# A change to a kernel

A Trainium2 kernel in raw Bass. Each change is traced through the code before it is run; then its result is given, and at the end why.

## The inputs

From the reference program:

~~~python
kernel_name = 'mk_decoder_postln_d1_seqx_r8_b4ac10'
~~~

The reference program's inputs, by name, type and shape:

~~~text
x: float32 [32, 128, 128]
ctx_1024: float32 [32, 128, 128]
L0_attn_weight: float32 [2048, 128]
L0_xattn_Wq: float32 [128, 128]
L0_xattn_bq: float32 [128]
L0_xattn_Wk: float32 [128, 128]
L0_xattn_bk: float32 [128]
L0_xattn_Wv: float32 [128, 128]
L0_xattn_bv: float32 [128]
L0_xattn_Wo: float32 [128, 128]
L0_xattn_bo: float32 [128]
L0_ffn_wqkv: float32 [2, 128, 1536]
L0_ffn_q_scale: float32 [2, 64]
L0_ffn_k_scale: float32 [2, 64]
L0_ffn_wo: float32 [2, 512, 128]
L0_ffn_ln_g: float32 [2, 128]
L0_ffn_ln_b: float32 [2, 128]
L0_ffn_w1: float32 [2, 128, 682]
L0_ffn_b1: float32 [2, 682]
L0_ffn_w2: float32 [2, 341, 128]
L0_ffn_b2: float32 [2, 128]
~~~

## The kernel

This version passes the check below. Parts that the changes do not touch are left out, as marked.

~~~python
from contextlib import ExitStack
import numpy as np
import concourse.bass as bass
from concourse import mybir
F32 = mybir.dt.float32
BF16 = mybir.dt.bfloat16
ALU = mybir.AluOpType
ACT = mybir.ActivationFunctionType
AX = mybir.AxisListType
T = 128
D = 128
H = 16
HD = D // H
GH = 4
G = H // GH
LH = 8
LD = 64
INNER = LH * LD
HID = 341
FC = (114, 114, 113)
FO = (0, 114, 228)
WINDOW = 64
EPS = 1e-5
MASKED = -1e30
STEP = 16
MLP_LAG = 2 * STEP
LETTERS = ("ADMO", "BENP")
SKEW = {"S": 1, "C": 2, "A": 3, "D": 3, "M": 3, "O": 4, "B": 4, "E": 4, "N": 5, "P": 5}
Z_LAG = tuple(STEP * (SKEW[letter] - SKEW["S"]) for letter in "AB")
SETS = ((0, 3), (3, 3), (6, 3), (9, 3), (12, 3), (15, 1))
SET_UP = (2, 2, 2, 2, 2, 6)
C_ID = 0
C_HOT = C_ID + 128
C_ROW = C_HOT + GH
C_FIRST = C_ROW + GH
C_SHIFT = C_FIRST
C_MASKN = C_SHIFT + 128
C_BAND = C_MASKN + 256
C_OWN = C_BAND + 128
C_COS = C_OWN + GH * 128
C_SIN = C_COS + 2 * LD
C_END = C_SIN + 2 * LD
ORDER_TENSOR = (
    "ONOAAONABSPPBABPZSZBCSAAZCSDSCZSCBBSCSECSDDSSDCSDEEMCCECME")
ORDER_VECTOR = (
    "NNNONOAAAAAPBBBPSSABSBOSCCCDDCCDDCCBDSSSEDESESESSSSESESSDMPSMMCPCSMCCESC")
ORDER_SCALAR = (
    "KOAANBSAPBASZZBBCAAZSYCSSDZDSSBBDCDECEDDCEEDCCEEEM")
ORDER_GPSIMD = (
    "NNSBASAAAABABBBBDDCEEMPMSCO")
def shape_constants():
    c = np.zeros((128, C_END), np.float32)
    p = np.arange(128)
    c[:, C_ID:C_ID + 128] = np.eye(128)
    c[:, C_SHIFT:C_SHIFT + 128] = np.eye(128, k=1)
    i, j = p[:, None], p[None, :]
    allowed = (j <= i) & (j >= i - WINDOW)
    band = np.abs(i - j) <= WINDOW
    for half in range(2):
        rows = p % 64 + 64 * half
        c[:, C_MASKN + 128 * half:C_MASKN + 128 * half + 128] = np.where(allowed[rows], 0.0, MASKED)
        cols = slice(64 - 64 * half, 128 - 64 * half)
        c[:, C_BAND + 64 * half:C_BAND + 64 * half + 64] = np.where(band[rows][:, cols], 0.0, MASKED)
    c[:, C_HOT:C_HOT + GH] = p[:, None] % 32 == np.arange(GH)
    c[:, C_ROW:C_ROW + GH] = (p[:, None] // HD) % GH == np.arange(GH)
    for n in range(GH):
        c[:, C_OWN + 128 * n:C_OWN + 128 * (n + 1)] = (p // HD) % GH == n
    half = np.arange(0, LD, 2, dtype=np.float32)
    inv = np.float32(1.0) / np.float32(10000.0) ** (half / np.float32(LD))
    t = np.arange(T, dtype=np.float32)
    freq = t[:, None] * inv[None, :]
    freq = np.concatenate([freq, freq], axis=-1)
    base = (half + np.float32(0.4 * LD)) / np.float32(1.4 * LD)
    power = (t - T // 2) / np.float32(WINDOW // 2)
    scale = base[None, :] ** power[:, None]
    scale = np.concatenate([scale, scale], axis=-1)
    sign = np.where(np.arange(LD) < LD // 2, -1.0, 1.0).astype(np.float32)
# ... lines 78 to 82 left out
    return c
def again(v):
    return not (isinstance(v, int) and v == 0)
def behind(v, back):
    return not isinstance(v, int) or v > back
def weave(order, parts):
    for letter in order:
        if letter in parts:
            next(parts[letter], None)
    for letter, part in parts.items():
        assert next(part, "end") == "end", (letter, "has steps that the order does not place")
class Stage:
    pass
def decoder_kernel(nc, x, ctx_in, consts, w_heads, wqT, bq, wkT, bk, wvT, bv, woT, bo,
                   wqkv, q_scale, k_scale, wo, ln_g, ln_b, w1, b1, w2, b2, out):
    B = x.shape[0]
    LAST = 5
    x_rows = x.rearrange("b t d -> (b t) d")
    ctx_rows = ctx_in.rearrange("b t d -> (b t) d")
    out_rows = out.rearrange("b t d -> (b t) d")
    with ExitStack() as ctx:
        def sb(name, shape, dt=F32):
            return ctx.enter_context(nc.sbuf_tensor(name, shape, dt))
        def sem(name):
            return ctx.enter_context(nc.semaphore(name))
        con = sb("con", [128, C_END])
        ident = con[:, C_ID:C_ID + 128]
        shift_m = con[:, C_SHIFT:C_SHIFT + 128]
        head_rows = con[:, C_ROW:C_ROW + GH].unsqueeze(2).to_broadcast([128, GH, 128])
        own = con[:, C_OWN:C_OWN + GH * 128].rearrange("p (j c) -> p j c", j=GH)
        ident_b = sb("ident_b", [128, 128], BF16)
        mask_n = [sb(f"mask_n{half}", [128, GH, 128], BF16) for half in range(2)]
        mask_w = [sb(f"mask_w{half}", [128, GH, 64], BF16) for half in range(2)]
        hot_b = sb("hot_b", [128, GH, 128], BF16)
        half_neg = sb("half_neg", [128, H])
        warm = sb("warm", [128, 2])
        wz = sb("wz", [128, H * 128])
        wq_s, wk_s, wv_s, wo_s = (sb(n, [128, 128]) for n in ("wq_s", "wk_s", "wv_s", "wo_s"))
        bv_r, bo_r = (sb(n, [128, 128]) for n in ("bv_r", "bo_r"))
        bq_c, bk_c = (sb(n, [128, 1]) for n in ("bq_c", "bk_c"))
        wqkv_s = [sb(f"wqkv_s{l}", [128, 3 * INNER]) for l in range(2)]
        wo3_s = [sb(f"wo3_s{l}", [128, LH // 2, 128]) for l in range(2)]
        w1_r = [sb(f"w1_r{l}", [128, 2 * HID]) for l in range(2)]
# ... lines 126 to 141 left out
        prep_v = sem("prepared_by_vector")
# ... lines 143 to 145 left out
        def stage(name):
            s = Stage()
            s.ps = ctx.enter_context(nc.psum_tensor(f"{name}_ps", [128, 1024], F32))
            s.b0, s.b1 = s.ps[:, 0:512], s.ps[:, 512:1024]
            s.xT_psum = sem(f"{name}_xT_psum")
            s.xT_ready = sem(f"{name}_xT_ready")
            s.scores_n_psum = sem(f"{name}_scores_n_psum")
            s.max_done = sem(f"{name}_max_done")
            s.scores_t_psum = sem(f"{name}_scores_t_psum")
            s.exp_done = sem(f"{name}_exp_done")
            s.resid = sem(f"{name}_resid")
            return s
        def norm_signals(s, name):
            s.moments = sem(f"{name}_moments")
            s.rstd = sem(f"{name}_rstd")
            s.normed = sem(f"{name}_normed")
        def local_signals(s, name):
# ... lines 163 to 174 left out
            s.qT_ready = sem(f"{name}_qT_ready")
            s.kT_psum = sem(f"{name}_kT_psum")
            s.kT_ready = sem(f"{name}_kT_ready")
            s.bias_ready = sem(f"{name}_bias_ready")
            s.inverse = sem(f"{name}_inverse")
            s.weights = sem(f"{name}_weights")
            s.eT_psum = sem(f"{name}_eT_psum")
            s.eT_ready = sem(f"{name}_eT_ready")
            s.av_psum = sem(f"{name}_av_psum")
            s.oT_ready = sem(f"{name}_oT_ready")
            s.proj_psum = sem(f"{name}_proj_psum")
            s.mid_done = sem(f"{name}_mid_done")
            s.mid_bias = sem(f"{name}_mid_bias")
            s.mid_moments = sem(f"{name}_mid_moments")
            s.mid_rstd = sem(f"{name}_mid_rstd")
            s.shifted_psum = sem(f"{name}_shifted_psum")
            s.hT_psum = sem(f"{name}_hT_psum")
            s.hT_ready = sem(f"{name}_hT_ready")
            s.hnorm = sem(f"{name}_hnorm")
            s.mlp_in_psum = sem(f"{name}_mlp_in_psum")
            s.gelu_done = sem(f"{name}_gelu_done")
            s.hid_done = sem(f"{name}_hid_done")
            s.mlp_psum = sem(f"{name}_mlp_psum")
        SELF, CROSS = stage("self"), stage("cross")
        LOC = [stage("local0"), stage("local1")]
        norm_signals(SELF, "self")
        norm_signals(CROSS, "cross")
        norm_signals(LOC[1], "local1")
        for l in range(2):
            local_signals(LOC[l], f"local{l}")
        SELF.z_psum = sem("self_z_psum")
# ... lines 206 to 227 left out
        LOC[0].kept = sem("local0_kept")
        LOC[1].base_bias = sem("local1_base_bias")
# ... lines 230 to 261 left out
        for l, s in enumerate(LOC):
# ... lines 263 to 270 left out
            s.sq = sb(f"{n}_sq", [128, 2, LH, LD])
            s.cosp = sb(f"{n}_cosp", [128, 2, LH, LD])
            s.k_hat_t = s.cosp[:, 0, :, :].rearrange("p h d -> p (h d)")
            s.q_hat = s.cosp[:, 1, :, :].rearrange("p h d -> p (h d)")
            s.sinp = sb(f"{n}_sinp", [128, 2, LH, LD])
            s.v = sb(f"{n}_v", [128, LH, LD])
            s.kT = sb(f"{n}_kT", [128, LH // 2, 128])
            s.qT = sb(f"{n}_qT", [128, LH // 2, 128])
            s.m = sb(f"{n}_m", [128, 2, LH // 2])
            s.bias = sb(f"{n}_bias", [128, 2, LH // 2])
            s.den = sb(f"{n}_den", [128, 2, LH // 2])
            s.rd = sb(f"{n}_rd", [128, 2, LH // 2])
            s.e = sb(f"{n}_e", [128, 2, LH // 2, 128])
            s.eT = sb(f"{n}_eT", [128, 2, LH // 2, 128])
            s.oT = sb(f"{n}_oT", [128, LH // 2, 128])
            s.mid = sb(f"{n}_mid", [128, 128])
            s.midb = sb(f"{n}_midb", [128, 128])
            s.hn = sb(f"{n}_hn", [128, 128])
            s.hT = sb(f"{n}_hT", [128, 128])
            s.gate = sb(f"{n}_gate", [128, 3, 128])
            s.hid = s.gate
            s.base = sb(f"{n}_base", [128, 128])
        LOC[0].keep = sb("local0_keep", [128, 128])
        LOC[1].out = sb("local1_out", [128, 128])
        block = ctx.enter_context(nc.Block())
        def loop(eng, iteration, prepare_local, before):
            fill = LAST + 1
            for n in range(fill):
                if n == before:
                    prepare_local()
                iteration(STEP * n)
            if B > fill:
                with eng.Fori(STEP * fill, STEP * B, STEP) as i:
                    iteration(i)
            for n in range(max(B, fill), B + LAST):
                iteration(STEP * n)
        def at(i, skew):
            if isinstance(i, int):
                v = i - STEP * skew
                return v if 0 <= v < STEP * B else None
            return i - STEP * skew if skew else i
        def lent(v):
            return min(v + MLP_LAG + STEP, STEP * B) if isinstance(v, int) else v + MLP_LAG + STEP
        def sample_rows(a, v):
            if isinstance(v, int):
                return a[v * (T // STEP):v * (T // STEP) + T, :]
            return a.rearrange("(b t) d -> b t d", t=T)[bass.ds(v // STEP, 1), :, :].rearrange("b t d -> (b t) d")
        SETUP = [
# ... lines 319 to 323 left out
        SETUP_LOCAL = []
# ... lines 325 to 330 left out
                (w2_s[l][0:FC[0], 0:2, :], w2[l][0:2 * FC[0], :].rearrange("(c p) n -> p c n", p=FC[0])),
                (w2_s[l][0:FC[2], 2, :], w2[l][2 * FC[0]:HID, :]),
            ]
            for half in range(2):
                for c in range(3):
                    lo = half * HID + FO[c]
                    SETUP_LOCAL.append((b1_r[l][0:FC[c], 3 * half + c:3 * half + c + 1],
                                        b1[l][lo:lo + FC[c]].rearrange("(p a) -> p a", a=1)))
            for k, s in enumerate((k_scale, q_scale)):
                SETUP_LOCAL.append((scale_r[l][:, k, :], s[l].partition_broadcast(128)))
                for a in range(2):
                    SETUP_LOCAL.append((scale_x[l][:, k, 32 * a:32 * a + 32],
                                        s[l][32 * (1 - a):32 * (1 - a) + 32].partition_broadcast(128)))
        LOADED = 16 * len(SETUP)
        LOCAL_LOADED = 16 * len(SETUP_LOCAL)
        PREP_V_FIXED = 8
        PREP_V_LOCAL = 14
        PREP_V_BIAS = 22
        N_PREP_P = 5
        def stages(eng, order, prepare_local, self_stage, cross_stage, attention_head, attention_tail, mlp_head, mlp_tail, self_values=None, gelu_table=None, exp_table=None):
            def iteration(i):
                parts = {}
                if at(i, SKEW["S"]) is not None:
                    parts["S"] = self_stage(at(i, SKEW["S"]))
                    if self_values is not None:
                        parts["Z"] = self_values(at(i, SKEW["S"]))
                if at(i, SKEW["C"]) is not None:
                    parts["C"] = cross_stage(at(i, SKEW["C"]))
                for l in range(2):
                    for letter, part in zip(LETTERS[l], (attention_head, attention_tail, mlp_head, mlp_tail)):
                        v = at(i, SKEW[letter])
                        if v is not None:
                            parts[letter] = part(l, v)
                if gelu_table is not None and (at(i, SKEW["O"]) is not None or at(i, SKEW["P"]) is not None):
                    parts["K"] = gelu_table()
                    parts["Y"] = exp_table()
                weave(order, parts)
            loop(eng, iteration, prepare_local, 3)
        @block.sync
        def _(sp):
            def prepare():
                for tile, source in SETUP:
                    sp.dma_start(tile, source).then_inc(loaded, 16)
            def prepare_local():
                for tile, source in SETUP_LOCAL:
                    sp.dma_start(tile, source).then_inc(local_loaded, 16)
            def iteration(i):
                v = at(i, 0)
                if v is not None:
                    if again(v):
                        sp.wait_ge(SELF.x_copied, v)
                    sp.dma_start(SELF.xin[:, :], sample_rows(x_rows, v)).then_inc(SELF.x_loaded, 16)
                    if not again(v):
                        sp.dma_start(con[:, 0:C_FIRST], consts[:, 0:C_FIRST]).then_inc(first_loaded, 16)
                        prepare()
                v = at(i, 1)
                if v is not None:
                    if again(v):
                        sp.wait_ge(CROSS.cT_psum, v)
                    sp.dma_start(CROSS.cin[:, :], sample_rows(ctx_rows, v)).then_inc(CROSS.c_loaded, 16)
                v = at(i, 5)
                if v is not None:
                    sp.wait_ge(LOC[1].normed, v + STEP)
                    sp.dma_start(sample_rows(out_rows, v), LOC[1].out[:, :]).then_inc(stored, 16)
            loop(nc.sync, iteration, prepare_local, 2)
            sp.wait_ge(stored, STEP * B)
        @block.tensor
        def _(pe):
            pe.wait_ge(first_loaded, 16)
            pe.wait_ge(prep_v, PREP_V_FIXED)
            def prepare_local():
                pe.wait_ge(local_loaded, LOCAL_LOADED)
                pe.wait_ge(SELF.z_ready, min(Z_LAG[0], STEP * B))
                for l in range(2):
                    for half in range(2):
                        for c in range(3):
                            lo = half * HID + FO[c]
                            last = nc.tensor.matmul(LOC[l].b0[0:FC[c], 3 * half + c:3 * half + c + 1],
                                                    w1_r[l][:, lo:lo + FC[c]], lb_c[l][:, :], start=True, stop=True)
                last.then_inc(prep_mm, 1)
                pe.wait_ge(prep_v, PREP_V_BIAS)
            def scores_bank(s, g):
                return s.odd if g % 2 else s.even
            def mask_band(s, pair, done):
                for g in pair:
                    r = 64 * (g % 2)
                    cells = scores_bank(s, g).rearrange("p (j t) -> p j t", j=GH)
                    for half in range(2):
                        last = nc.tensor.matmul(cells[64 * half:64 * half + 64, :, 64 - 64 * half:128 - 64 * half],
                                                ident_b[r:r + 64, r:r + 64], mask_w[half][r:r + 64, :, :],
                                                start=False, stop=True, skip_group_check=True)
                    last.then_inc(done, 4)
            def mask_local(s):
                for a, bank in enumerate((s.b0, s.b1)):
                    rows = slice(64 * a, 64 * a + 64)
                    for half in range(2):
                        last = nc.tensor.matmul(bank[64 * half:64 * half + 64, :], ident_b[rows, rows], mask_n[half][rows, :, :],
                                         start=False, stop=True, skip_group_check=True)
                    last.then_inc(s.scores_n_psum, 8)
            def head_scores(s, pair):
                for j in range(GH):
                    for g in pair:
                        rows = slice(32 * g, 32 * g + 32)
                        last = nc.tensor.matmul(scores_bank(s, g)[:, 128 * j:128 * j + 128], s.qmb[rows, j, :], s.kb[rows, :],
                                                start=(j == 0), stop=(j == GH - 1 and not s.windowed), skip_group_check=True)
                        if j == GH - 1 and not s.windowed:
                            last.then_inc(s.scores_n_psum, 4)
                if s.windowed:
                    mask_band(s, pair, s.scores_n_psum)
# ... lines 440 to 498 left out
            def self_values(v):
                s = SELF
                for g in range(G):
# ... lines 502 to 513 left out
                    nc.tensor.matmul(LOC[l].b1 if g % 2 else LOC[l].b0, s.kT[:, :], wz[:, 512 * g:512 * g + 512],
                                     start=True, stop=True).then_inc(s.z_psum, 4)
                    yield
            def cross_stage(v):
# ... lines 518 to 529 left out
                pe.wait_ge(s.xT_ready, v + STEP)
                nc.tensor.matmul(s.b0[:, 0:128], wk_s[:, :], s.xT[:, 0:128], start=True, stop=True).then_inc(s.k_psum, STEP)
                nc.tensor.matmul(s.b1[:, 0:128], wq_s[:, :], s.xT[:, 128:256], start=True, stop=True)
                nc.tensor.matmul(s.b1[:, 128:256], s.xT[:, 0:128], wv_s[:, :], start=True, stop=True).then_inc(s.qv_psum, STEP)
                yield
                yield from core16(s, v)
# ... lines 536 to 553 left out
            def z_gone(l, v, g):
                w = v + Z_LAG[l]
                if not isinstance(v, int) or w < STEP * B:
                    pe.wait_ge(SELF.z_ready, w + 4 * g + 4)
            def attention_head(l, v):
# ... lines 559 to 562 left out
                if again(v):
                    pe.wait_ge(s.mid_done, v)
                nc.tensor.transpose(s.b1[:, 0:128], s.x[:, :], ident).then_inc(s.xT_psum, STEP)
                yield
# ... lines 567 to 590 left out
            def attention_tail(l, v):
# ... lines 592 to 607 left out
                pe.wait_ge(s.eT_ready, v + STEP)
                for p in range(LH // 2):
                    for a in range(2):
                        last = nc.tensor.matmul(s.b0[64 * a:64 * a + 64, 128 * p:128 * p + 128], s.v[:, 2 * p + a, :],
                                                s.eT[:, a, p, :], start=True, stop=True)
                last.then_inc(s.av_psum, STEP)
                yield
                pe.wait_ge(s.oT_ready, v + STEP)
                for p in range(LH // 2):
                    last = nc.tensor.matmul(s.b1[:, 0:128], s.oT[:, p, :], wo3_s[l][:, p, :],
                                            start=(p == 0), stop=(p == LH // 2 - 1))
                last.then_inc(s.proj_psum, STEP)
                yield
            def mlp_head(l, v):
                s = LOC[l]
                pe.wait_ge(s.mid_done, v + STEP)
                if l == 0:
                    pe.wait_ge(SELF.acc, lent(v))
                else:
                    pe.wait_ge(CROSS.resid, lent(v))
                nc.tensor.matmul(s.m0[:, 0:64], shift_m, s.mid[:, 64:128], start=True, stop=True)\
                    .then_inc(s.shifted_psum, STEP)
                yield
                pe.wait_ge(s.hnorm, v + STEP)
                nc.tensor.transpose(s.m1[:, 0:128], s.hn[:, :], ident).then_inc(s.hT_psum, STEP)
                yield
            def mlp_tail(l, v):
                s = LOC[l]
                pe.wait_ge(s.hT_ready, v + STEP)
                for c in range(3):
                    lo = HID + FO[c]
                    last = nc.tensor.matmul(s.m0[0:FC[c], 128 * c:128 * c + 128], w1_s[l][:, lo:lo + FC[c]],
                                            s.hT[:, :], start=True, stop=True)
                last.then_inc(s.mlp_in_psum, 8)
                yield
                for c in range(3):
                    last = nc.tensor.matmul(s.m1[0:FC[c], 128 * c:128 * c + 128], w1_s[l][:, FO[c]:FO[c] + FC[c]],
                                            s.hT[:, :], start=True, stop=True)
                last.then_inc(s.mlp_in_psum, 8)
                yield
                pe.wait_ge(s.hid_done, v + STEP)
                for c in range(3):
                    last = nc.tensor.matmul(s.m0[:, 0:128], s.hid[0:FC[c], c, :], w2_s[l][0:FC[c], c, :],
                                            start=(c == 0), stop=(c == 2))
                last.then_inc(s.mlp_psum, STEP)
                yield
# ... lines 654 to 656 left out
        def _(act):
            for g in range(G):
                act.dma_start(wz[:, 512 * g:512 * g + 512], w_heads[:, 512 * g:512 * g + 512]).then_inc(wz_loaded[g], 16)
            act.wait_ge(prep_v, PREP_V_FIXED)
            nc.scalar.activation(warm[:, 0:1], SELF.z[:, 0, 128:129], ACT.Exp)
            def prepare_local():
                act.wait_ge(prep_v, PREP_V_BIAS)
            def shifts(s, v):
                act.wait_ge(s.neg_psum, v + STEP)
                nc.scalar.activation(s.negT[:, :], s.even.bitcast(BF16)[:, 0:128], ACT.Copy).then_inc(s.neg_ready, STEP)
            def exps(s, v, k):
                g = s.pairs[k // 2][k % 2]
                act.wait_ge(s.scores_t_psum, v + 4 * k + 4)
                nc.scalar.activation(s.e[:, GH * g:GH * g + GH, :], (s.odd if g % 2 else s.even).rearrange("p (j t) -> p j t", j=GH),
                                     ACT.Exp, scale=1.0 / float(np.sqrt(HD))).then_inc(s.exp_done, 4)
            def self_stage(v):
                s = SELF
# ... lines 674 to 685 left out
            def self_values(v):
                s = SELF
                for g in range(G):
                    bank = LOC[g // 2].b1 if g % 2 else LOC[g // 2].b0
                    act.wait_ge(s.z_psum, v + 4 * g + 4)
                    nc.scalar.activation(s.z[:, GH * g:GH * g + GH, 0:128], bank.rearrange("p (j n) -> p j n", j=GH), ACT.Copy)\
                        .then_inc(s.z_ready, 4)
                    yield
# ... lines 694 to 750 left out
            def mlp_head(l, v):
                s = LOC[l]
                act.wait_ge(s.hT_psum, v + STEP)
                nc.scalar.activation(s.hT[:, :], s.m1[:, 0:128], ACT.Copy).then_inc(s.hT_ready, STEP)
                yield
            def mlp_tail(l, v):
                s = LOC[l]
                act.wait_ge(s.mlp_in_psum, v + 8)
                for c in range(3):
                    last = nc.scalar.activation(s.gate[0:FC[c], c, :], s.m0[0:FC[c], 128 * c:128 * c + 128], ACT.Gelu,
                                                bias=b1_s[l][0:FC[c], 3 + c:4 + c])
                last.then_inc(s.gelu_done, STEP)
                yield
            def gelu_table():
                nc.scalar.activation(warm[:, 1:2], warm[:, 0:1], ACT.Gelu)
                yield
            def exp_table():
                nc.scalar.activation(warm[:, 1:2], warm[:, 0:1], ACT.Exp)
                yield
            stages(nc.scalar, ORDER_SCALAR, prepare_local, self_stage, cross_stage, attention_head, attention_tail, mlp_head, mlp_tail,
                   self_values=self_values, gelu_table=gelu_table, exp_table=exp_table)
        @block.vector
        def _(dve):
            nc.vector.memset(SELF.z[:, :, 128:129], 1.0).then_inc(prep_v, 1)
            for s in (SELF, CROSS):
                nc.vector.memset(s.neg[:, :], 0.0).then_inc(prep_v, 1)
            nc.vector.memset(CROSS.vm[:, :], 0.0).then_inc(prep_v, 1)
            for s in LOC:
                nc.vector.memset(s.xT[64:128, 0:1], 0.0).then_inc(prep_v, 1)
                nc.vector.memset(s.ss[:, :, 1:2], 1e-24).then_inc(prep_v, 1)
            dve.wait_ge(loaded, LOADED)
            dve.wait_ge(prep_p, 1)
            def prepare_local():
                dve.wait_ge(prep_v, PREP_V_FIXED)
                dve.wait_ge(local_loaded, LOCAL_LOADED)
                for l in range(2):
                    nc.vector.tensor_scalar(w1_s[l][:, :], w1_r[l][:, :], lg_c[l][:, :], None, ALU.mult).then_inc(prep_v, 1)
                for l in range(2):
                    nc.vector.tensor_tensor(cos_t[l][:, :, :], scale_r[l][:, :, :],
                                            con[:, C_COS:C_COS + 2 * LD].rearrange("p (a d) -> p a d", a=2), ALU.mult)\
                        .then_inc(prep_v, 1)
                    nc.vector.tensor_tensor(sin_t[l][:, :, :], scale_x[l][:, :, :],
                                            con[:, C_SIN:C_SIN + 2 * LD].rearrange("p (a d) -> p a d", a=2), ALU.mult)\
                        .then_inc(prep_v, 1)
                dve.wait_ge(prep_mm, 1)
                for l in range(2):
                    for c0, c1, f in ((0, 2, FC[0]), (2, 3, FC[2]), (3, 5, FC[0]), (5, 6, FC[2])):
                        nc.vector.tensor_tensor(b1_s[l][0:f, c0:c1], LOC[l].b0[0:f, c0:c1], b1_r[l][0:f, c0:c1], ALU.add)\
                            .then_inc(prep_v, 1)
            def head_max(s, v, k):
                g = s.pairs[k // 2][k % 2]
                dve.wait_ge(s.scores_n_psum, v + 4 * k + 4)
                nc.vector.tensor_reduce(s.neg[:, 32 * g:32 * g + GH],
                                        (s.odd if g % 2 else s.even).rearrange("p (j t) -> p j t", j=GH), AX.X, ALU.max,
                                        negate=True).then_inc(s.max_done, 4)
            def moments(s, v):
                dve.wait_ge(s.resid, v + STEP)
                nc.vector.bn_stats(s.st[:, 0, :], s.r[:, :]).then_inc(s.moments, 8)
                yield
                dve.wait_ge(s.moments, v + 8)
                nc.vector.bn_aggr(s.mv[:, :], s.st[:, 0, :]).then_inc(s.moments, 4)
                dve.wait_ge(s.moments, v + 12)
                nc.vector.tensor_scalar(s.ve[:, :], s.mv[:, 1:2], EPS, None, ALU.add).then_inc(s.moments, 4)
            def normalise(s, v, out):
                dve.wait_ge(s.rstd, v + STEP)
                nc.vector.tensor_scalar(out, s.r[:, :], s.mv[:, 0:1], s.rs[:, :], ALU.subtract, ALU.mult)\
                    .then_inc(s.normed, STEP)
            def self_stage(v):
# ... lines 819 to 822 left out
                for n, (h0, hn) in enumerate(SETS):
                    bank = (s.b0 if n % 2 else s.b1)[:, 0:129 * hn].rearrange("p (j n) -> p j n", n=129)
                    dve.wait_ge(s.av_psum, v + (STEP if n == 5 else 2 * n + 2))
                    nc.vector.reciprocal(s.rd[:, h0:h0 + hn].unsqueeze(2), bank[:, :, 128:129]).then_inc(s.rden, SET_UP[n])
                    yield
                    dve.wait_ge(s.rden, v + (STEP if n == 5 else 2 * n + 2))
                    for j in range(hn):
# ... lines 830 to 836 left out
                        else:
                            nc.vector.scalar_tensor_tensor(out=s.y[:, h % 2, :], in0=bank[:, j, 0:128], scalar=s.rd[:, h:h + 1],
                                                           in1=before, op0=ALU.mult, op1=ALU.add).then_inc(s.acc, 1)
                    yield
                dve.wait_ge(s.acc, v + STEP)
                nc.vector.tensor_tensor(s.r[:, :], s.y[:, 0, :], s.y[:, 1, :], ALU.add).then_inc(s.resid, STEP)
                yield from moments(s, v)
                yield
# ... lines 845 to 849 left out
            def cross_stage(v):
# ... lines 851 to 853 left out
                nc.vector.scalar_tensor_tensor(out=s.qmb[:, :, :], in0=query, scalar=bq_c[:, :], in1=head_rows,
                                               op0=ALU.add, op1=ALU.mult).then_inc(s.low, STEP)
                yield
                cells = s.vm[:, :].rearrange("p (j r) -> p j r", r=136)[:, :, 0:128].rearrange("p j (g x) -> p j g x", g=G)
                nc.vector.tensor_tensor(cells[:, :, :, 0:HD], s.b1[:, 128:256].rearrange("p (g j d) -> p j g d", g=G, j=GH),
                                        bv_r[:, :].rearrange("p (g j d) -> p j g d", g=G, j=GH), ALU.add).then_inc(s.v_own, STEP)
                yield
                nc.vector.scalar_tensor_tensor(out=s.qm[:, :, :], in0=query, scalar=bq_c[:, :], in1=head_rows,
                                               op0=ALU.add, op1=ALU.mult).then_inc(s.q_wide, STEP)
                yield
                for g in range(G):
# ... lines 865 to 870 left out
                dve.wait_ge(s.av_psum, v + STEP)
                nc.vector.tensor_tensor(s.o[:, :], s.b0[:, 0:128], s.o[:, :], ALU.mult).then_inc(s.o_ready, STEP)
                yield
                dve.wait_ge(s.proj_psum, v + STEP)
                dve.wait_ge(s.x_bias, v + STEP)
                nc.vector.tensor_tensor(s.r[:, :], s.b1[:, 0:128], s.xb[:, :], ALU.add).then_inc(s.resid, STEP)
                yield from moments(s, v)
                yield
                if again(v):
                    dve.wait_ge(LOC[0].kept, v)
                    dve.wait_ge(LOC[0].mid_done, v)
                normalise(s, v, LOC[0].x[:, :])
                yield
            def attention_head(l, v):
                s = LOC[l]
                for a, bank in enumerate((s.b0, s.b1)):
# ... lines 887 to 893 left out
                    nc.vector.tensor_tensor(
                        s.sinp[:, a, :, :].rearrange("p h (u d) -> p h u d", u=2), halves[:, :, ::-1, :],
                        sin_t[l][:, a, :].rearrange("p (u d) -> p u d", u=2).unsqueeze(1).to_broadcast([128, LH, 2, LD // 2]),
                        ALU.mult).then_inc(s.turned, 4)
                    yield
                    nc.vector.tensor_reduce(s.ss[:, LH * a:LH * a + LH, 0:1], s.sq[:, a, :, :], AX.X, ALU.add)\
# ... lines 900 to 904 left out
            def attention_tail(l, v):
                s = LOC[l]
                for a, bank in enumerate((s.b0, s.b1)):
                    dve.wait_ge(s.scores_n_psum, v + 8 * a + 8)
                    nc.vector.tensor_reduce(s.m[:, a, :], bank.rearrange("p (c t) -> p c t", c=LH // 2), AX.X, ALU.max, negate=True)\
                        .then_inc(s.max_done, 8)
                    yield
                    dve.wait_ge(s.max_done, v + 8 * a + 8)
                    dve.wait_ge(s.rnorm_q, v + STEP)
                    nc.vector.tensor_tensor(s.bias[:, a, :], s.m[:, a, :], s.rq[:, a, :], ALU.mult).then_inc(s.bias_ready, 8)
                    yield
                for a in range(2):
                    dve.wait_ge(s.exp_done, v + 8 * a + 8)
                    nc.vector.reciprocal(s.rd[:, a, :], s.den[:, a, :]).then_inc(s.inverse, 8)
                    yield
                dve.wait_ge(s.proj_psum, v + STEP)
                if again(v):
                    dve.wait_ge(s.hnorm, v)
                    dve.wait_ge(s.mid_bias, v)
                nc.vector.tensor_tensor(s.mid[:, :], s.b1[:, 0:128], s.x[:, :], ALU.add).then_inc(s.mid_done, STEP)
                yield
            def mlp_head(l, v):
                s = LOC[l]
                dve.wait_ge(s.mid_done, v + STEP)
                nc.vector.bn_stats(s.st[:, 0, :], s.mid[:, 0:64]).then_inc(s.mid_moments, 4)
                yield
                dve.wait_ge(s.shifted_psum, v + STEP)
                nc.vector.bn_stats(s.st[:, 1, :], s.m0[:, 0:64]).then_inc(s.mid_moments, 4)
                yield
                dve.wait_ge(s.mid_moments, v + 8)
                nc.vector.bn_aggr(s.mv2[:, :], s.st[:, :, :].rearrange("p a b -> p (a b)")).then_inc(s.mid_moments, 4)
                dve.wait_ge(s.mid_moments, v + 12)
                nc.vector.tensor_scalar(s.ve2[:, :], s.mv2[:, 1:2], EPS, None, ALU.add).then_inc(s.mid_moments, 4)
                yield
                dve.wait_ge(s.mid_rstd, v + STEP)
                nc.vector.tensor_scalar(s.hn[:, 0:64], s.mid[:, 0:64], s.mv2[:, 0:1], s.rs2[:, :],
                                        ALU.subtract, ALU.mult).then_inc(s.hnorm, 8)
                nc.vector.tensor_scalar(s.hn[:, 64:128], s.m0[:, 0:64], s.mv2[:, 0:1], s.rs2[:, :],
                                        ALU.subtract, ALU.mult).then_inc(s.hnorm, 8)
                yield
            def mlp_tail(l, v):
                s = LOC[l]
                dve.wait_ge(s.mlp_in_psum, v + STEP)
                dve.wait_ge(s.gelu_done, v + STEP)
                for c in range(3):
                    last = nc.vector.scalar_tensor_tensor(
                        out=s.hid[0:FC[c], c, :], in0=s.m1[0:FC[c], 128 * c:128 * c + 128], scalar=b1_s[l][0:FC[c], c:c + 1],
                        in1=s.gate[0:FC[c], c, :], op0=ALU.add, op1=ALU.mult)
                last.then_inc(s.hid_done, STEP)
                yield
                dve.wait_ge(s.mlp_psum, v + STEP)
                dve.wait_ge(s.mid_bias, v + STEP)
                if l == 0:
                    if again(v):
                        dve.wait_ge(LOC[1].mid_done, v)
                    nc.vector.tensor_tensor(LOC[1].x[:, :], s.m0[:, 0:128], s.midb[:, :], ALU.add).then_inc(s.resid, STEP)
                    yield
                else:
                    nc.vector.tensor_tensor(s.r[:, :], s.m0[:, 0:128], s.midb[:, :], ALU.add).then_inc(s.resid, STEP)
                    yield from moments(s, v)
                    yield
                    if again(v):
                        dve.wait_ge(stored, v)
                    normalise(s, v, s.out[:, :])
                yield
            stages(nc.vector, ORDER_VECTOR, prepare_local, self_stage, cross_stage, attention_head, attention_tail, mlp_head, mlp_tail)
        @block.gpsimd
        def _(pool):
            nc.gpsimd.memset(half_neg[:, :], -0.5).then_inc(prep_p, 1)
            def copy(out, in_):
                return nc.gpsimd.tensor_scalar(out, in_, 1.0, 0.0, ALU.mult, ALU.add)
            def first_constants():
                pool.wait_ge(first_loaded, 16)
                copy(ident_b[:, :], ident).then_inc(made_first, 1)
                copy(hot_b[:, :, :], con[:, C_HOT:C_HOT + GH].unsqueeze(2).to_broadcast([128, GH, 128])).then_inc(made_first, 1)
            def other_constants():
                pool.wait_ge(loaded, LOADED)
                for tiles, at_, width in ((mask_n, C_MASKN, 128), (mask_w, C_BAND, 64)):
                    for half, tile in enumerate(tiles):
                        lo = at_ + width * half
                        copy(tile[:, :, :], con[:, lo:lo + width].unsqueeze(1).to_broadcast([128, GH, width])).then_inc(prep_p, 1)
            def prepare_local():
                pool.wait_ge(local_loaded, LOCAL_LOADED)
                pool.wait_ge(prep_v, PREP_V_LOCAL)
            def inverse_root(s, v, moments_done, ve, out, done):
                pool.wait_ge(moments_done, v + STEP)
                nc.gpsimd.tensor_tensor(out, ve[:, :], half_neg[:, 0:1], ALU.pow).then_inc(done, STEP)
            def self_stage(v):
                s = SELF
# ... lines 994 to 1008 left out
            def cross_stage(v):
                s = CROSS
                pool.wait_ge(SELF.normed, v + STEP)
                if again(v):
                    pool.wait_ge(s.resid, v)
                nc.gpsimd.tensor_tensor(s.xb[:, :], s.x[:, :], bo_r[:, :], ALU.add).then_inc(s.x_bias, STEP)
                yield
                inverse_root(s, v, s.moments, s.ve, s.rs[:, :], s.rstd)
                yield
            def attention_head(l, v):
# ... lines 1019 to 1024 left out
                else:
                    pool.wait_ge(LOC[0].kept, v + STEP)
                    if again(v):
                        pool.wait_ge(s.mid_bias, v)
                    nc.gpsimd.tensor_tensor(s.base[:, :], LOC[0].keep[:, :], b2_r[l][:, :], ALU.add).then_inc(s.base_bias, STEP)
                yield
                def inverse_norm(a, done):
                    heads = slice(LH * a, LH * a + LH)
                    pool.wait_ge(s.square_sum, v + 8 * a + 8)
                    nc.gpsimd.tensor_tensor(s.rn[:, heads], s.sc[:, heads], half_neg[:, 0:LH], ALU.pow).then_inc(done, STEP)
                    yield
                pool.wait_ge(s.turned, v + 8)
                nc.gpsimd.tensor_tensor(s.cosp[:, 0, :, :], s.cosp[:, 0, :, :], s.sinp[:, 0, :, :], ALU.add).then_inc(s.k_roped, STEP)
                yield
                yield from inverse_norm(0, s.rnorm_k)
                pool.wait_ge(s.turned, v + STEP)
                nc.gpsimd.tensor_tensor(s.cosp[:, 1, :, :], s.cosp[:, 1, :, :], s.sinp[:, 1, :, :], ALU.add).then_inc(s.q_roped, STEP)
                yield
                pool.wait_ge(s.k_roped, v + STEP)
                pool.wait_ge(s.rnorm_k, v + STEP)
                nc.gpsimd.tensor_tensor(s.cosp[:, 0, :, :], s.cosp[:, 0, :, :],
                                        s.rn[:, 0:LH].unsqueeze(2).to_broadcast([128, LH, LD]), ALU.mult).then_inc(s.k_hat, STEP)
                yield
                yield from inverse_norm(1, s.rnorm_q)
            def attention_tail(l, v):
                s = LOC[l]
                for a in range(2):
                    pool.wait_ge(s.inverse, v + 8 * a + 8)
                    nc.gpsimd.tensor_tensor(s.e[:, a, :, :], s.e[:, a, :, :],
                                            s.rd[:, a, :].unsqueeze(2).to_broadcast([128, LH // 2, 128]), ALU.mult)\
                        .then_inc(s.weights, 8)
                    yield
            def mlp_head(l, v):
                s = LOC[l]
                pool.wait_ge(s.mid_done, v + STEP)
                addend = b2_r[l] if l == 0 else s.base
                if l == 1:
                    pool.wait_ge(s.base_bias, v + STEP)
                nc.gpsimd.tensor_tensor(s.midb[:, :], s.mid[:, :], addend[:, :], ALU.add).then_inc(s.mid_bias, STEP)
                yield
                inverse_root(s, v, s.mid_moments, s.ve2, s.rs2[:, :], s.mid_rstd)
                yield
            def mlp_tail(l, v):
                s = LOC[l]
                if l == 1:
                    inverse_root(s, v, s.moments, s.ve, s.rs[:, :], s.rstd)
                yield
            stages(nc.gpsimd, ORDER_GPSIMD, prepare_local, self_stage, cross_stage, attention_head, attention_tail, mlp_head, mlp_tail)
def kernel(**inputs):
    import numpy as _np
    import concourse.bacc as _bacc
    from concourse import mybir as _mybir
    from concourse.bass_utils import run_bass_kernel_spmd as _run
    a = {k: _np.ascontiguousarray(v) for k, v in inputs.items()}
# ... lines 1079 to 1090 left out
    args = [nc.dram_tensor(n, t.shape, _mybir.dt.from_np(t.dtype), kind="ExternalInput").ap()
            for n, t in arrays.items()]
    args.append(nc.dram_tensor("out", a["x"].shape, _mybir.dt.float32, kind="ExternalOutput").ap())
# ... lines 1094 to 1097 left out
~~~

## The check

Each version is built for the chip and then run in the instruction-level simulator with its race detector on. The run must end, and the outputs must be finite and agree with the reference within bounds. A version can fail by a data race, a semaphore race, a deadlock, NaN or inf, wrong values, a read of memory that it has not written, or a refusal by the build. The simulator fills memory that was never written with NaN and refuses most reads of bytes that still belong to an earlier tile.

## Change 1, to the kernel above

~~~diff
--- before.py
+++ after.py
@@ -33,17 +33,16 @@
 C_HOT = C_ID + 128
 C_ROW = C_HOT + GH
 C_FIRST = C_ROW + GH
-C_SHIFT = C_FIRST
-C_MASKN = C_SHIFT + 128
+C_MASKN = C_FIRST
 C_BAND = C_MASKN + 256
 C_OWN = C_BAND + 128
 C_COS = C_OWN + GH * 128
 C_SIN = C_COS + 2 * LD
 C_END = C_SIN + 2 * LD
 ORDER_TENSOR = (
-    "ONOAAONABSPPBABPZSZBCSAAZCSDSCZSCBBSCSECSDDSSDCSDEEMCCECME")
+    "OOAAONABSPPBABPZSZBCSAAZCSDSCZSCBBSCSECSDDSSDCSDEECCECME")
 ORDER_VECTOR = (
-    "NNNONOAAAAAPBBBPSSABSBOSCCCDDCCDDCCBDSSSEDESESESSSSESESSDMPSMMCPCSMCCESC")
+    "NNONOAAAAAPBBBPSSABSBOSCCCDDCCDDCCBDSSSEDESESESSSSESESSDPSMMCPCSMCCESC")
 ORDER_SCALAR = (
     "KOAANBSAPBASZZBBCAAZSYCSSDZDSSBBDCDECEDDCEEDCCEEEM")
 ORDER_GPSIMD = (
@@ -52,7 +51,6 @@
     c = np.zeros((128, C_END), np.float32)
     p = np.arange(128)
     c[:, C_ID:C_ID + 128] = np.eye(128)
-    c[:, C_SHIFT:C_SHIFT + 128] = np.eye(128, k=1)
     i, j = p[:, None], p[None, :]
     allowed = (j <= i) & (j >= i - WINDOW)
     band = np.abs(i - j) <= WINDOW
@@ -107,7 +105,6 @@
             return ctx.enter_context(nc.semaphore(name))
         con = sb("con", [128, C_END])
         ident = con[:, C_ID:C_ID + 128]
-        shift_m = con[:, C_SHIFT:C_SHIFT + 128]
         head_rows = con[:, C_ROW:C_ROW + GH].unsqueeze(2).to_broadcast([128, GH, 128])
         own = con[:, C_OWN:C_OWN + GH * 128].rearrange("p (j c) -> p j c", j=GH)
         ident_b = sb("ident_b", [128, 128], BF16)
@@ -187,7 +184,8 @@
             s.mid_bias = sem(f"{name}_mid_bias")
             s.mid_moments = sem(f"{name}_mid_moments")
             s.mid_rstd = sem(f"{name}_mid_rstd")
-            s.shifted_psum = sem(f"{name}_shifted_psum")
+            s.shifted = sem(f"{name}_shifted")
+            s.shifted_end = sem(f"{name}_shifted_end")
             s.hT_psum = sem(f"{name}_hT_psum")
             s.hT_ready = sem(f"{name}_hT_ready")
             s.hnorm = sem(f"{name}_hnorm")
@@ -283,7 +281,8 @@
             s.e = sb(f"{n}_e", [128, 2, LH // 2, 128])
             s.eT = sb(f"{n}_eT", [128, 2, LH // 2, 128])
             s.oT = sb(f"{n}_oT", [128, LH // 2, 128])
-            s.mid = sb(f"{n}_mid", [128, 128])
+            s.mid = sb(f"{n}_mid", [128, 3, 64])
+            s.halves = s.mid[:, 0::2, :]
             s.midb = sb(f"{n}_midb", [128, 128])
             s.hn = sb(f"{n}_hn", [128, 128])
             s.hT = sb(f"{n}_hT", [128, 128])
@@ -343,9 +342,9 @@
                                         s[l][32 * (1 - a):32 * (1 - a) + 32].partition_broadcast(128)))
         LOADED = 16 * len(SETUP)
         LOCAL_LOADED = 16 * len(SETUP_LOCAL)
-        PREP_V_FIXED = 8
-        PREP_V_LOCAL = 14
-        PREP_V_BIAS = 22
+        PREP_V_FIXED = 10
+        PREP_V_LOCAL = 16
+        PREP_V_BIAS = 24
         N_PREP_P = 5
         def stages(eng, order, prepare_local, self_stage, cross_stage, attention_head, attention_tail, mlp_head, mlp_tail, self_values=None, gelu_table=None, exp_table=None):
             def iteration(i):
@@ -374,7 +373,17 @@
             def prepare_local():
                 for tile, source in SETUP_LOCAL:
                     sp.dma_start(tile, source).then_inc(local_loaded, 16)
+            def shift_tokens(l, v):
+                s = LOC[l]
+                if not again(v):
+                    sp.wait_ge(prep_v, PREP_V_FIXED)
+                sp.wait_ge(s.mid_done, v + STEP)
+                sp.dma_start(s.mid[1:113, 1, :], s.mid[0:112, 2, :]).then_inc(s.shifted, 16)
+                sp.dma_start(s.mid[113:128, 1, :], s.mid[112:127, 2, :]).then_inc(s.shifted_end, 16)
             def iteration(i):
+                v = at(i, 5)
+                if v is not None:
+                    shift_tokens(1, v)
                 v = at(i, 0)
                 if v is not None:
                     if again(v):
@@ -388,6 +397,9 @@
                     if again(v):
                         sp.wait_ge(CROSS.cT_psum, v)
                     sp.dma_start(CROSS.cin[:, :], sample_rows(ctx_rows, v)).then_inc(CROSS.c_loaded, 16)
+                v = at(i, 3)
+                if v is not None:
+                    shift_tokens(0, v)
                 v = at(i, 5)
                 if v is not None:
                     sp.wait_ge(LOC[1].normed, v + STEP)
@@ -620,14 +632,10 @@
                 yield
             def mlp_head(l, v):
                 s = LOC[l]
-                pe.wait_ge(s.mid_done, v + STEP)
                 if l == 0:
                     pe.wait_ge(SELF.acc, lent(v))
                 else:
                     pe.wait_ge(CROSS.resid, lent(v))
-                nc.tensor.matmul(s.m0[:, 0:64], shift_m, s.mid[:, 64:128], start=True, stop=True)\
-                    .then_inc(s.shifted_psum, STEP)
-                yield
                 pe.wait_ge(s.hnorm, v + STEP)
                 nc.tensor.transpose(s.m1[:, 0:128], s.hn[:, :], ident).then_inc(s.hT_psum, STEP)
                 yield
@@ -777,6 +785,7 @@
             nc.vector.memset(CROSS.vm[:, :], 0.0).then_inc(prep_v, 1)
             for s in LOC:
                 nc.vector.memset(s.xT[64:128, 0:1], 0.0).then_inc(prep_v, 1)
+                nc.vector.memset(s.mid[0:1, 1, :], 0.0).then_inc(prep_v, 1)
                 nc.vector.memset(s.ss[:, :, 1:2], 1e-24).then_inc(prep_v, 1)
             dve.wait_ge(loaded, LOADED)
             dve.wait_ge(prep_p, 1)
@@ -921,26 +930,24 @@
                 if again(v):
                     dve.wait_ge(s.hnorm, v)
                     dve.wait_ge(s.mid_bias, v)
-                nc.vector.tensor_tensor(s.mid[:, :], s.b1[:, 0:128], s.x[:, :], ALU.add).then_inc(s.mid_done, STEP)
+                nc.vector.tensor_tensor(s.halves, s.b1[:, 0:128].rearrange("p (u d) -> p u d", u=2),
+                                        s.x[:, :].rearrange("p (u d) -> p u d", u=2), ALU.add).then_inc(s.mid_done, STEP)
                 yield
             def mlp_head(l, v):
                 s = LOC[l]
                 dve.wait_ge(s.mid_done, v + STEP)
-                nc.vector.bn_stats(s.st[:, 0, :], s.mid[:, 0:64]).then_inc(s.mid_moments, 4)
-                yield
-                dve.wait_ge(s.shifted_psum, v + STEP)
-                nc.vector.bn_stats(s.st[:, 1, :], s.m0[:, 0:64]).then_inc(s.mid_moments, 4)
+                dve.wait_ge(s.shifted, v + STEP)
+                dve.wait_ge(s.shifted_end, v + STEP)
+                nc.vector.bn_stats(s.st[:, 0, :], s.mid[:, 0:2, :].rearrange("p u d -> p (u d)")).then_inc(s.mid_moments, 8)
                 yield
                 dve.wait_ge(s.mid_moments, v + 8)
-                nc.vector.bn_aggr(s.mv2[:, :], s.st[:, :, :].rearrange("p a b -> p (a b)")).then_inc(s.mid_moments, 4)
+                nc.vector.bn_aggr(s.mv2[:, :], s.st[:, 0, :]).then_inc(s.mid_moments, 4)
                 dve.wait_ge(s.mid_moments, v + 12)
                 nc.vector.tensor_scalar(s.ve2[:, :], s.mv2[:, 1:2], EPS, None, ALU.add).then_inc(s.mid_moments, 4)
                 yield
                 dve.wait_ge(s.mid_rstd, v + STEP)
-                nc.vector.tensor_scalar(s.hn[:, 0:64], s.mid[:, 0:64], s.mv2[:, 0:1], s.rs2[:, :],
-                                        ALU.subtract, ALU.mult).then_inc(s.hnorm, 8)
-                nc.vector.tensor_scalar(s.hn[:, 64:128], s.m0[:, 0:64], s.mv2[:, 0:1], s.rs2[:, :],
-                                        ALU.subtract, ALU.mult).then_inc(s.hnorm, 8)
+                nc.vector.tensor_scalar(s.hn[:, :], s.mid[:, 0:2, :].rearrange("p u d -> p (u d)"), s.mv2[:, 0:1], s.rs2[:, :],
+                                        ALU.subtract, ALU.mult).then_inc(s.hnorm, STEP)
                 yield
             def mlp_tail(l, v):
                 s = LOC[l]
@@ -1060,7 +1067,8 @@
                 addend = b2_r[l] if l == 0 else s.base
                 if l == 1:
                     pool.wait_ge(s.base_bias, v + STEP)
-                nc.gpsimd.tensor_tensor(s.midb[:, :], s.mid[:, :], addend[:, :], ALU.add).then_inc(s.mid_bias, STEP)
+                nc.gpsimd.tensor_tensor(s.midb[:, :].rearrange("p (u d) -> p u d", u=2), s.halves,
+                                        addend[:, :].rearrange("p (u d) -> p u d", u=2), ALU.add).then_inc(s.mid_bias, STEP)
                 yield
                 inverse_root(s, v, s.mid_moments, s.ve2, s.rs2[:, :], s.mid_rstd)
                 yield
~~~

### Trace

1. Hunks in order.
 - C_SHIFT and its 128 columns of `con` leave; later offsets drop by 128.
 - ORDER_TENSOR loses one N and one M. ORDER_VECTOR loses one N and one M.
 - `shifted_psum` becomes `shifted` and `shifted_end`.
 - `s.mid` becomes [128, 3, 64], with `halves` = slots 0 and 2.
 - PREP_V_* rise by 2.
 - SP gains `shift_tokens`: local1 at the head of an iteration, local0 before the store.
 - PE `mlp_head` loses the shift matmul into m0, its `mid_done` wait and one yield.
 - Vector gains a memset of `mid[0:1, 1, :]`, writes `halves`, and uses one bn_stats and one `hn` op.
 - Pool reads `halves` for `midb`.

2. Constants. Removing 128 columns shifts C_MASKN through C_SIN together, since each is defined from the one before. `con` loses 512 B per partition; the two `mid` tiles gain 256 B each, so the space is level. The setup lines that load `con`, and lines 78 to 82, are left out; printed users go by name, and no printed use of C_SHIFT or `shift_m` remains. Two semaphores are added net (four new, two gone). Part of the declarations is left out, so the total against the 256 on the core, of which some are reserved, cannot be formed.

3. Weave counts. `weave` asserts that each part is exhausted. PE `mlp_head` now has one yield (after the transpose); the tensor order holds one N ("OOAAONAB") and one M ("ECME"). The vector `mlp_head` has three yields: statistics, aggregation, `hn`. The vector order has N three times ("NNON") and M three times ("PSMMCPCSM"). Both agree.

4. prep_v. Vector memsets: z 1, neg 2, vm 1, and three per LOC, 6. Total 10 = PREP_V_FIXED. Add 2 for w1_s and 4 for cos/sin: 16. Add 8 bias adds: 24. All three constants agree.

5. Is the shift the same function? The old matmul had eye(k=1), so output row m is row m-1 of columns 64:128, and row 0 is zero. The DMAs write rows 1..112 from 0..111 and rows 113..127 from 112..126, slot 2 into slot 1. Row 0 is memset and never written again. `mid[:, 0:2, :]` flattened is the first half followed by the shifted second half, which is the old `hn` content. Aggregating one 128-wide bn_stats replaces two 64-wide ones, the form that `moments` already applies to `s.r[:, :]`. `midb` takes slots 0 and 2 against columns 0:64 and 64:128. Values hold.

6. Counts per sample. `mid_moments`: 8 + 4 + 4 = 16, with waits at v+8, v+12 and, on Pool, v+16. `hnorm`: one increment of 16; printed waiters use v+STEP or v. Each DMA adds 16 to its own semaphore, so `shifted` and `shifted_end` reach v+16 exactly when both have landed. The DMA page warns against sharing one semaphore between DMAs in flight; here each has its own.

7. Can the DMAs race? First sample, v=0: SP waits `prep_v` 10 and `mid_done` 16, then reads slot 2 and writes slot 1. Vector waits `shifted` 16 and `shifted_end` 16 before bn_stats. Sample 1: vector writes `halves` only after its own program passed both waits for sample 0 and `dve.wait_ge(s.hnorm, v)`, so the DMA reads are finished. SP's second write of slot 1 follows `mid_done` 32, which follows `hnorm` 16, so the old `hn` read is finished. A middle sample in the Fori repeats this with v symbolic. Pool's read of `halves` overlaps slot 1 in time with the DMA write, but its bytes are slots 0 and 2; the next write of them waits `mid_bias`. The memset of row 0 reaches its reader through `dve.wait_ge(prep_v, PREP_V_FIXED)` in `prepare_local`. Disjoint bytes or a wait cover each pair.

8. PE without the removed wait. Its m1 transpose waits `hnorm` v+16, which comes after `mid_done` v+16, so that order is subsumed. The waits on `SELF.acc` and `CROSS.resid` at `lent(v)` stay ahead of the first use of m0 or m1. The first m0 write is now in `mlp_tail` on the same in-order queue. Removing vector's reads of m0 only removes hazards. LOC b1 reuse is held by PE's own `mid_done` wait in `attention_head`; part of `self_values` is left out.

9. Can SP's in-order queue deadlock? Iteration n, steady state.
 - Local1 shift of sample n-5 waits `mid_done` from E (skew 4), made in iteration n-1. Iteration n-1 needs only SP work of iterations up to n-1, so this is met. N at the head of iteration n on Pool, vector and PE then proceeds.
 - The x load waits `x_copied` for sample n-1, and S (skew 1) does that in iteration n. The c load waits `cT_psum` for sample n-2, from C in iteration n. Local0's shift of sample n-3 sits behind both. M on vector stands at "DPSMM", after many S and C steps; on PE the only M follows nearly all C steps. The transpose and copy lines are left out, so their exact slots are unseen; of the printed lines, none that could precede them needs M of the same iteration.
 - Local0's `mid_done` comes from the last vector D, before the first M, and needs no later SP work.
 - The store waits `normed` from the last P, after "MM". SP has issued the local0 shift by then.

10. Edge iterations. At n=3 the local0 shift has v=0, and the local1 shift begins at n=5. `prepare_local` on SP is at n=2, before either. After B iterations `at` returns None for finished skews, and the local1 shift runs until n = B+4, matching N. For n=B+4, v = 16(B-1), `mid_done` reaches 16B: met.

11. Operand rules. `tensor_tensor` for `mid` takes b1 from PSUM and `x` from SBUF, one PSUM input as the PSUM page requires. `halves` steps partitions only by dim 0. Pool touches SBUF alone. The DMAs name partitions in dim 0, 112 and 15 rows of 256 B contiguous runs, fp32 on both sides, no cast, so SP may issue them. The memset starts at partition 0. Nothing here is illegal by the printed lines.

12. Forecast. No fault was found. The riskiest access is the SP DMA into slot 1 of `mid` beside vector's read and next overwrite; `dve.wait_ge(s.shifted, v + STEP)` with `dve.wait_ge(s.shifted_end, v + STEP)` closes it, and `sp.wait_ge(s.mid_done, v + STEP)` closes the other side. What remains is a cycle through the unseen `x_copied` step. The version is expected to pass.

Verdict before the run: it passes the check (chance of passing: 85 in 100).

### Result

The version passed the check.

## Why change 1 passed

A near version deadlocked:

~~~text
DeadlockException: Deadlock detected!
simulate(): machine quiescent with 5 timeline(s) still parked — deadlock:
  Core 0: DVE waits for SP, SP waits for DVE.
  The program has branches, so an instruction said to be still to come may never run.
  Core 0: DVE is stuck at I-4080 (EventSemaphore, just before kernel.py:943): local0_shifted (Sem176) is 32 and must be >= 48. SP I-138 (DMACopy, kernel.py:383) would add 16, but comes 2 instructions after I-135, where SP is stuck; 4 more instructions would add to it.
[cut]
~~~

From that version to this one:

~~~diff
--- before.py
+++ after.py
@@ -379,6 +379,4 @@
                     sp.wait_ge(prep_v, PREP_V_FIXED)
                 sp.wait_ge(s.mid_done, v + STEP)
-                if again(v):
-                    sp.wait_ge(s.hnorm, v)
                 sp.dma_start(s.mid[1:113, 1, :], s.mid[0:112, 2, :]).then_inc(s.shifted, 16)
                 sp.dma_start(s.mid[113:128, 1, :], s.mid[112:127, 2, :]).then_inc(s.shifted_end, 16)
@@ -400,11 +398,11 @@
                         sp.wait_ge(CROSS.cT_psum, v)
                     sp.dma_start(CROSS.cin[:, :], sample_rows(ctx_rows, v)).then_inc(CROSS.c_loaded, 16)
+                v = at(i, 3)
+                if v is not None:
+                    shift_tokens(0, v)
                 v = at(i, 5)
                 if v is not None:
                     sp.wait_ge(LOC[1].normed, v + STEP)
                     sp.dma_start(sample_rows(out_rows, v), LOC[1].out[:, :]).then_inc(stored, 16)
-                v = at(i, 3)
-                if v is not None:
-                    shift_tokens(0, v)
             loop(nc.sync, iteration, prepare_local, 2)
             sp.wait_ge(stored, STEP * B)
~~~

The riskiest point is the in-order SP queue. `shift_tokens(0, v)` now stands before `sp.wait_ge(LOC[1].normed, v + STEP)`.

On vector the local1 tail has four yields, and `normalise` is the fourth P, in "DPSMMCPCSM". The first M stands before it and waits on `s.shifted`. The shift must therefore be issued before SP blocks on `normed`.

The near version had the store first. Iterations 3 and 4 have no store, so `local0_shifted` reaches 16 and then 32. Iteration 5 has the first store and local0's v = 32, so the first M needs 48. The message says exactly that: 32, "must be >= 48", with the DMA that would add 16 behind I-135, where SP is stuck. I-135 is likely the `normed` wait: local0's `mid_done` of 48 comes from the last D, before that M, and `hnorm` of 32 comes from iteration 4.

The rule, from the code and the message: each engine takes its waits in program order.

The deleted `sp.wait_ge(s.hnorm, v)` is redundant. Vector waits on `hnorm` v before it raises `mid_done` to v + 16, for which SP waits.

The trace in hindsight. The forecast was right. Step 9 decided it: the store needs `normed` "from the last P, after "MM"", and the local0 shift is issued before that. The near run confirms that this order matters.

Step 9 has one false count: on PE the only M "follows nearly all C steps". In "ECCECME" no C follows M, so it follows every C; the conclusion stands.

The other counts hold: `prep_v` 10, 16 and 24; one N and one M on PE; three of each on vector; 512 B removed and 512 B added; `mid_moments` 8 + 4 + 4.

Steps 2, 8 and 9 partly rested on left-out lines: semaphore declarations, bank reuse and the `x_copied` step. The pass settles those doubts in the simulator. A chip run was not run.

To carry over. When a change adds a DMA to an in-order queue that also holds a store, check that the DMA is issued before any wait whose increment lies, in the consumer's program, behind the consumer's wait for that DMA. Test the first iteration in which both exist.
